# A change to a kernel

A Trainium2 kernel in Tile. Each change is traced through the code before it is run; then its result is given, and at the end why.

## The inputs

From the reference program:

~~~python
kernel_name = 'mk_cond_seq_d2_seqx_r2_c563f6'
~~~

The reference program's inputs, by name, type and shape:

~~~text
x: float32 [8, 512, 512]
cond_2048: float32 [8, 1024]
mask_BxSx1_fk1: float32 [8, 512, 1]
mask_BxS_ff1: float32 [8, 512]
L0_cond_ln_w: float32 [512]
L0_cond_ln_b: float32 [512]
L0_cond_Wq: float32 [512, 512]
L0_cond_bq: float32 [512]
L0_cond_Wk: float32 [512, 512]
L0_cond_bk: float32 [512]
L0_cond_Wv: float32 [512, 512]
L0_cond_bv: float32 [512]
L0_cond_W_emb: float32 [1024, 1024]
L0_cond_b_emb: float32 [1024]
L0_cond_ln2_w: float32 [512]
L0_cond_ln2_b: float32 [512]
L0_cond_W_out: float32 [512, 512]
L0_cond_b_out: float32 [512]
L1_cond_norm_w: float32 [512]
L1_cond_norm_b: float32 [512]
L1_cond_q_w: float32 [512, 512]
L1_cond_q_b: float32 [512]
L1_cond_k_w: float32 [512, 512]
L1_cond_k_b: float32 [512]
L1_cond_v_w: float32 [512, 512]
L1_cond_v_b: float32 [512]
L1_cond_emb_w: float32 [1024, 1024]
L1_cond_emb_b: float32 [1024]
L1_cond_sb_norm_w: float32 [512]
L1_cond_sb_norm_b: float32 [512]
L1_cond_out_w: float32 [512, 512]
L1_cond_out_b: float32 [512]
~~~

## The kernel

This version passes the check below. Parts that the changes do not touch are left out, as marked.

~~~python
from contextlib import ExitStack
from itertools import chain, islice
import concourse.bass as bass
import concourse.tile as tile
from concourse import mybir
from concourse.masks import make_identity
from concourse._compat import with_exitstack
F32 = mybir.dt.float32
F32R = mybir.dt.float32r
AF = mybir.ActivationFunctionType
ALU = mybir.AluOpType
AX = mybir.AxisListType
B, S, D, TE = 8, 512, 512, 1024
P = 128
NC = S // P
ND = D // P
EPS = 1e-5
MASK = 1.0e6
MM = 216
TR = 107
COLS = {"ln_w": 4, "ln_b": 4, "ln2_w": 4, "ln2_b": 4, "b_emb": 8, "mask": 32}
COL = {}
_n = 0
for _l in ("L0", "L1"):
    for _k, _w in COLS.items():
        COL[_l, _k] = _n
        _n += _w
@with_exitstack
def kernel_body(ctx: ExitStack, tc: tile.TileContext, x, cond, mask0, mask1, w0, w1, out):
    nc = tc.nc
    layers = {"L0": w0, "L1": w1}
    masks = {"L0": mask0, "L1": mask1}
    const = ctx.enter_context(tc.tile_pool(name="const", bufs=1))
    wp = ctx.enter_context(tc.tile_pool(name="wp", bufs=1))
    sb = ctx.enter_context(tc.tile_pool(name="sb", bufs=2))
    sm = ctx.enter_context(tc.tile_pool(name="sm", bufs=2))
    ps = ctx.enter_context(tc.tile_pool(name="ps", bufs=2, space=bass.MemoryType.PSUM))
    dr = ctx.enter_context(tc.tile_pool(name="dr", bufs=1, space=bass.MemoryType.DRAM))
    BUFS = {"xc": 4, "xT": 8, "v": 4, "A": 11, "hl": 2, "yT": 4, "y": 3, "stk": 6, "z": 1, "h": 1}
    BUFS.update({"bWq": 1, "bWk": 1, "bWv": 1})
    BANKS = {"mm": 2, "S": 2, "ST": 2, "a": 1, "d": 1}
    def big(tag, name, dtype=F32, shape=(P, 512)):
        return sb.tile(list(shape), dtype, name=name, tag=tag, bufs=BUFS[tag])
    def bank(tag, name, parts=P):
        return ps.tile([parts, 512], F32, name=name, tag=tag, bufs=BANKS[tag])
    def mm_bank(name):
        return bank("mm", name)
    def chunk(i):
        return slice(i * P, (i + 1) * P)
    full = slice(0, 512)
    ident = const.tile([P, P], F32, name="ident")
    make_identity(nc, ident)
    mhalf = const.tile([P, NC], F32, name="mhalf")
    nc.gpsimd.memset(mhalf, -0.5)
    cols = const.tile([P, 112], F32, name="cols")
    def load_cols(l, keys, queue):
        n = sum(COLS[k] for k in keys)
        base = COL[l, keys[0]]
        rows = big("A", f"rows{l}{base}", shape=(n, P))
        for k in keys:
            r = COL[l, k] - base
            if k == "mask":
                src = masks[l].rearrange("b (c p) -> (b c) p", p=P)
            else:
                src = layers[l][k].rearrange("(r c) -> r c", c=P)
            queue.dma_start(rows[r : r + COLS[k], :], src)
        return rows, base, n
    def prep_cols(rows, base, n):
        cps = mm_bank(f"cps{base}")
        nc.tensor.transpose(cps[:, :n], rows, ident[:n, :n])
        nc.vector.tensor_copy(cols[:, base : base + n], cps[:, :n])
    def col(l, k, i):
        c = COL[l, k] + i
        return cols[:, c : c + 1]
    sel8 = const.tile([P, 8], F32, name="sel8")
# ... lines 76 to 78 left out
    eg = const.tile([P, 4, 32], F32, name="eg")
# ... lines 80 to 82 left out
    lows = const.tile([P, 1], F32, name="lows")
    nc.vector.tensor_reduce(lows, ident[:, 1:34:32], AX.X, ALU.add, negate=True)
    mbd = {}
    def load_mask():
        mrow = big("v", "mrow", shape=(2 * B, 512))
        for i, l in enumerate(masks):
            nc.scalar.dma_start(mrow[B * i : B * i + B], masks[l])
        return mrow
    def prep_mask(mrow):
        nc.gpsimd.tensor_scalar(mrow, mrow, -1.0, MASK, ALU.add, ALU.mult)
        mhl = big("hl", "mhl", F32R, (2 * B, 2, 512))
        nc.gpsimd.tensor_scalar(mhl[:, 0, :], mrow, 1.0, 0.0, ALU.mult, ALU.add)
        nc.gpsimd.tensor_tensor(mhl[:, 1, :], mrow, mhl[:, 0, :].bitcast(F32), ALU.subtract)
        d = dr.tile([2 * B, 2, 512], F32, name="mbd")
        nc.gpsimd.dma_start(d, mhl.bitcast(F32))
        mbd["L0"], mbd["L1"] = d[0:B], d[B : 2 * B]
    W = {"L0": {}, "L1": {}}
    def load_w(l, k):
        raw = big("stk", f"raw{l}{k}", shape=(P, ND, 512))
        for j in range(ND):
            nc.sync.dma_start(raw[:, j, :], layers[l][k][chunk(j), :])
        W[l]["raw" + k] = raw
    def split_w(l, k):
        raw = W[l]["raw" + k]
        W[l][k] = ([], [])
        for j in range(ND):
            hi = wp.tile([P, 512], F32R, name=f"{l}{k}h{j}", tag=f"{k}h{j}")
            lo = wp.tile([P, 512], F32R, name=f"{l}{k}l{j}", tag=f"{k}l{j}")
# ... lines 111 to 121 left out
    ROW = {"Wq": 0, "Wk": 32}
    def bias_begin(l):
        bf = big("y", f"bf{l}", shape=(64, 512))
        nc.gpsimd.memset(bf, 0.0)
        W[l]["lnb"] = big("y", f"lnb{l}", shape=(P, ND, P))
        W[l]["bf"], W[l]["bps"] = bf, bank("a", f"bps{l}", 64)
    def bias_load(l, keys, queue):
        for k in keys:
            r = ROW[k]
            queue.dma_start(W[l]["bf"][r : r + 2, :], layers[l]["b" + k[1]].partition_broadcast(2))
    def bias_cast(l):
        c = COL[l, "ln_b"]
        nc.vector.tensor_copy(W[l]["lnb"], cols[:, c : c + ND].unsqueeze(2).broadcast_to([P, ND, P]))
    def bias_fold(l, k):
        r = slice(ROW[k], ROW[k] + 32)
        bps, bf = W[l]["bps"], W[l]["bf"]
        for j in range(ND):
            nc.tensor.matmul(
                bps[r, :], W[l]["lnb"][:, j, 0:32], W[l]["raw" + k][:, j, :], start=(j == 0), stop=(j == ND - 1)
            )
        nc.vector.tensor_tensor(bf[r], bps[r], bf[r], ALU.add)
    def load_wide(l, k):
        t = big("b" + k, f"wide{l}{k}")
        nc.sync.dma_start(t, layers[l]["b" + k[1]].partition_broadcast(P))
        W[l]["wide" + k] = t
    def bias_wide(l, k):
        t = W[l]["wide" + k]
        wp_ = bank("d", f"wps{l}{k}")
        for j in range(ND):
            nc.tensor.matmul(
                wp_, W[l]["lnb"][:, j, :], W[l]["raw" + k][:, j, :], start=(j == 0), stop=(j == ND - 1)
            )
        nc.vector.tensor_tensor(t, t, wp_, ALU.add)
    def bias_rows():
        bhl = big("bWk", "bhl", F32R)
        nc.gpsimd.memset(bhl.bitcast(F32), 0.0)
        nc.gpsimd.memset(bhl[96:98].bitcast(F32), 1.0)
        W["L0"]["bhl"] = bhl
    def bias_split():
        r = slice(ROW["Wk"], ROW["Wk"] + 32)
        bf = W["L0"]["bf"]
        bhi = big("y", "bhi", F32R, (64, 512))
        nc.vector.tensor_copy(bhi[r], bf[r])
        nc.vector.scalar_tensor_tensor(
            W["L0"]["bhl"][r], bhi[r].bitcast(F32), lows[r], bf[r], ALU.mult, ALU.add
        )
    def bias_cols(l):
        bt = bank("S", "bt")
        bf = W[l]["bf"]
        for g in range(4):
            nc.tensor.transpose(bt[:, 64 * g : 64 * g + 64], bf[:, chunk(g)], ident[:64, :64])
        bc = const.tile([P, 4, 2], F32, name="bcol")
        nc.vector.tensor_copy(bc, bt[:, 0:256].rearrange("p (g c e) -> p g c e", g=4, c=2)[:, :, :, 0])
        W[l]["bcol"] = bc
    def load_bo(l):
        bo = const.tile([P, 512], F32, name=f"bo{l}", tag="bo")
        nc.sync.dma_start(bo, layers[l]["bo"].partition_broadcast(P))
        W[l]["bo"] = bo
    silT = const.tile([P, 8, 32], F32, name="silT")
    def prep_cond():
        cs = big("hl", "cs", shape=(B, TE))
        th = big("hl", "th", shape=(B, TE))
        nc.sync.dma_start(cs, cond)
        nc.gpsimd.tensor_scalar(cs, cs, 0.5, 0.0, ALU.mult, ALU.add)
        nc.scalar.activation(th, cs, AF.Tanh)
        nc.vector.scalar_tensor_tensor(cs, th, 1.0, cs, ALU.add, ALU.mult)
        cp = mm_bank("cp")
        for kb in range(8):
            nc.tensor.transpose(cp[:, 8 * kb : 8 * kb + 8], cs[:, chunk(kb)], ident[:8, :8])
        nc.gpsimd.memset(silT, 0.0)
        nc.vector.tensor_copy(silT[:, :, 0:8], cp[:, 0:64].rearrange("p (k b) -> p k b", k=8))
    def load_emb(l, queue):
        W[l]["we"] = []
        for h in range(2):
            for t in range(2):
                raw = big("stk", f"we{l}{h}{t}", shape=(P, 4, 512))
                load = queue.dma_start(
                    raw,
                    layers[l]["W_emb"][512 * t : 512 * t + 512, 512 * h : 512 * h + 512].rearrange(
                        "(k p) e -> p k e", p=P
                    ),
                )
                tc.keep_in_program_order(load)
                W[l]["we"].append(raw)
    def prep_emb(l):
        ssb = []
        for h in range(2):
            ep = mm_bank(f"ep{l}{h}")
            for t in range(2):
                raw = W[l]["we"][2 * h + t]
                for cg in range(4):
                    nc.tensor.matmul(
                        ep[32 * cg : 32 * cg + 32, :], silT[:, 4 * t + cg, :], raw[:, cg, :],
                        start=(t == 0), stop=(t == 1),
                    )
                yield 4 * MM
            ev = big("y", f"ev{l}{h}")
            nc.vector.tensor_copy(ev, ep)
            sp = mm_bank(f"sp{l}{h}")
            for j in range(ND):
                nc.tensor.matmul(sp[:, 8 * j : 8 * j + 8], ev[:, chunk(j)], sel8, start=True, stop=True)
                yield 2 * MM
            t = const.tile([P, ND, 8], F32, name=f"emb{l}{h}")
            for j in range(ND):
                nc.vector.tensor_scalar(
                    t[:, j, :], sp[:, 8 * j : 8 * j + 8], col(l, "b_emb", 4 * h + j), None, ALU.add
                )
            ssb.append(t)
        sc = const.tile([P, ND, 8], F32, name=f"sc{l}")
        sh = const.tile([P, ND, 8], F32, name=f"sh{l}")
        nc.vector.tensor_scalar(ssb[0], ssb[0], 1.0, None, ALU.add)
        for j in range(ND):
            nc.vector.tensor_scalar(sc[:, j, :], ssb[0][:, j, :], col(l, "ln2_w", j), None, ALU.mult)
            nc.vector.scalar_tensor_tensor(
                sh[:, j, :], ssb[0][:, j, :], col(l, "ln2_b", j), ssb[1][:, j, :], ALU.mult, ALU.add
            )
        for t in (sc, sh):
            nc.vector.tensor_scalar(t, t, 0.5, None, ALU.mult)
        W[l]["sc"], W[l]["sh"] = sc, sh
    def normalize(srcs, tag, dve=False):
        s, n = tag[0], len(srcs)
        mv = sm.tile([P, NC, 2], F32, name=f"mv{tag}", tag="mv" + s)
        for c in range(n):
            st = sm.tile([P, 6], F32, name=f"st{tag}{c}", tag="st" + s)
            nc.vector.bn_stats(st, srcs[c])
            nc.vector.bn_aggr(mv[:, c, :], st)
        ve = sm.tile([P, NC], F32, name=f"ve{tag}", tag="ve" + s)
        nc.gpsimd.tensor_scalar(ve[:, :n], mv[:, :n, 1], 1.0, EPS, ALU.mult, ALU.add)
        rstd = sm.tile([P, NC], F32, name=f"rs{tag}", tag="rs" + s)
        nc.gpsimd.tensor_tensor(rstd[:, :n], ve[:, :n], mhalf[:, :n], ALU.pow)
        if not dve:
            nm = sm.tile([P, NC], F32, name=f"nm{tag}", tag="nm" + s)
            nc.gpsimd.tensor_scalar(nm[:, :n], mv[:, :n, 0], -1.0, 0.0, ALU.mult, ALU.add)
        for c in range(n):
            if dve:
                nc.vector.tensor_scalar(
                    srcs[c], srcs[c], mv[:, c, 0:1], rstd[:, c : c + 1], ALU.subtract, ALU.mult
                )
                continue
            nc.gpsimd.tensor_scalar(
                srcs[c], srcs[c], nm[:, c : c + 1], rstd[:, c : c + 1], ALU.add, ALU.mult
            )
    st = {}
    def load_x(l, b, src, dve=False):
        xs = []
        for c in range(NC):
            xt = big("xc", f"x{l}{b}{c}")
            nc.sync.dma_start(xt, src[chunk(c), :])
            xs.append(xt)
        normalize(xs, f"f{l}{b}", dve)
        st[l, "xs", b] = xs
    def behind(first, after):
        tc.add_manual_dep(
            first.ins, after.ins.name,
            mybir.DependencyInfo(mybir.DependencyClass.NoSync, mybir.DependencyReason.DATA),
            reason="burst",
        )
    def run(gen):
        for _ in gen:
            pass
    def mix(a, b, na, nb):
        a, b = iter(a), iter(b)
        live = [True, True]
        while any(live):
            for i, (g, n) in enumerate(((a, na), (b, nb))):
                for _ in range(n):
                    c = next(g, None)
                    if c is None:
                        live[i] = False
                        break
                    yield c
    def pair(l, b, name):
        if l == "L1" or (name == "x" and b % 2 == 0):
            return lambda j: [big("xT", f"{name}{p}{l}{b}{j}", F32R) for p in "hl"]
        blocks = [big("stk", f"{name}{p}{l}{b}", F32R, (P, ND, 512)) for p in "hl"]
        return lambda j: [t[:, j, :] for t in blocks]
    def transpose_x(l, b, tag="mm"):
        xs = st.pop((l, "xs", b))
        hi, lo = [], []
# ... lines 301 to 311 left out
        st[l, "xT", b] = (hi, lo)
    def project(pt, left, right, lsl, rsl, extra=None):
        n = 3 * ND + (extra is not None)
        i = 0
# ... lines 316 to 322 left out
        if extra is not None:
            nc.tensor.matmul(pt, extra[0], extra[1], start=False, stop=True)
            yield MM
    def values(l, b):
        vs = st[l, "v", b] = []
        for c in range(NC):
            vp = mm_bank(f"vp{l}{b}{c}")
            yield from project(vp, st[l, "xT", b], W[l]["Wv"], chunk(c), full)
            t = big("v", f"v{l}{b}{c}")
            m = col(l, "mask", 4 * b + c)
            nc.scalar.activation(t, vp, AF.Copy, scale=m)
            nc.vector.scalar_tensor_tensor(t, W[l]["wideWv"], m, t, ALU.mult, ALU.add)
            vs.append(t)
    def hidden(l, b, tag="mm"):
        ys = st.pop((l, "ys", b))
        sc, sh = W[l]["sc"], W[l]["sh"]
        hh, hl = [], []
# ... lines 340 to 357 left out
    def output(l, b, res, dst, chunks=range(NC), per=NC, tag="y"):
        h = st[l, "h", b]
        for c in chunks:
            xr = big(tag, f"xr{l}{b}{c}")
            nc.sync.dma_start(xr, res[chunk(c), :])
            (nc.vector if per < NC else nc.gpsimd).tensor_tensor(xr, xr, W[l]["bo"], ALU.add)
            op = mm_bank(f"op{l}{b}{c}")
            yield from project(op, h[c // per], W[l]["Wo"], chunk(c % per), full)
            nc.vector.tensor_tensor(xr, xr, op, ALU.add)
            nc.sync.dma_start(dst[chunk(c), :], xr)
    x1 = [dr.tile([S, D], F32, name=f"x1_{b}") for b in range(B)]
    def l0_k(b):
# ... lines 370 to 373 left out
        ks = sm.tile([P, 4], F32, name=f"ks{b}", tag="ks")
        ke = []
        for i in range(4):
            kp = mm_bank(f"kp{b}{i}")
            yield from project(kp, W["L0"]["Wk"], st["L0", "xT", b], chunk(i), full, (W["L0"]["bhl"][:, chunk(i)], kr))
            nm = sm.tile([P, 1], F32, name=f"km{b}{i}", tag="km")
# ... lines 380 to 383 left out
        rk = sm.tile([P, 4], F32, name=f"rk{b}", tag="rk")
        nc.vector.reciprocal(rk, ks)
        st["ke", b], st["rk", b] = ke, rk
    def l0_kn(b):
        ke = st.pop(("ke", b))
        kn = []
        for c in range(NC):
            tp = bank("S", f"kt{b}{c}")
            for i in range(4):
                nc.tensor.transpose(tp[:, chunk(i)], ke[i][:, chunk(c)], ident)
                yield TR
            t = big("A", f"kn{b}{c}")
            nc.scalar.copy(t, tp)
            kn.append(t)
        st["kn", b] = kn
    def l0_att(b):
        kn, vs, rk = st.pop(("kn", b)), st.pop(("L0", "v", b)), st.pop(("rk", b))
        at = bank("a", f"at{b}")
        for i in range(4):
            for c in range(NC):
                for u in range(2):
                    h = slice(P * i + 64 * u, P * i + 64 * u + 64)
                    nc.tensor.matmul(
                        at[64 * u : 64 * u + 64, 64 * i : 64 * i + 64],
                        kn[c][:, h],
                        vs[c][:, h],
                        start=(c == 0),
                        stop=(c == NC - 1),
                    )
        ab = big("hl", f"ab{b}", shape=(P, 4, 130))
        nc.gpsimd.memset(ab, 0.0)
        nc.gpsimd.memset(ab[0:64, :, 128:129], 1.0)
        nc.gpsimd.memset(ab[64:128, :, 129:130], 1.0)
        at4 = at[:, 0:256].rearrange("p (i e) -> p i e", i=4)
        for u in range(2):
            r = slice(64 * u, 64 * u + 64)
            nc.vector.tensor_tensor(
                ab[r, :, r], at4[r], rk[r].unsqueeze(2).broadcast_to([64, 4, 64]), ALU.mult
            )
        st["ab", b] = ab
    def l0_q(b):
        qe = []
        for c in range(NC):
            qp = mm_bank(f"qp{b}{c}")
            yield from project(qp, st["L0", "xT", b], W["L0"]["Wq"], chunk(c), full)
            t = big("A", f"qe{b}{c}")
            t3 = t.rearrange("p (h d) -> p h d", h=8)
            nc.vector.tensor_tensor(t, qp, W["L0"]["wideWq"], ALU.add)
            qm = sm.tile([P, 8], F32, name=f"qm{b}{c}", tag="qm")
            nc.vector.tensor_reduce(qm, t3, AX.X, ALU.max)
# ... lines 434 to 437 left out
    def l0_y(b):
        qe, ab = st.pop(("qe", b)), st.pop(("ab", b))
# ... lines 440 to 449 left out
        for c in range(NC):
            y = big("xc", f"yL0{b}{c}")
            for hf in range(2):
# ... lines 453 to 460 left out
                rd = sm.tile([P, 2, 2], F32, name=f"rd{b}{c}{hf}", tag="rd")
                nc.vector.reciprocal(rd, y3[:, :, 128:130])
                nc.vector.tensor_tensor(
                    y[:, 256 * hf : 256 * hf + 256].rearrange("p (u h d) -> p u h d", u=2, h=2),
                    y3[:, :, 0:128].rearrange("p u (h d) -> p u h d", h=2),
                    rd.unsqueeze(3).broadcast_to([P, 2, 2, 64]),
                    ALU.mult,
                )
            ys.append(y)
        normalize(ys, f"bL0{b}")
        st["L0", "ys", b] = ys
    qst, kst = [], []
    kc = const.tile([8, 4], F32, name="kc")
    nc.vector.tensor_reduce(kc, ident[0:8, 0:8].rearrange("p (j t) -> p j t", t=2), AX.X, ALU.add)
    def l1_init(i):
        q = big("stk", f"qst{i}", F32R, (106, 4, 512))
        k = big("stk", f"kst{i}", F32R, (106, 4, 512))
        nc.gpsimd.memset(q[96:98].bitcast(F32), 1.0)
        for j in range(4):
            t = big("y", f"kc{i}{j}", F32R, (8, 512))
            nc.vector.tensor_copy(t, kc[:, j : j + 1].broadcast_to([8, 512]))
            nc.sync.dma_start(k[98:106, j, :].bitcast(F32), t.bitcast(F32))
        qst.append(q)
        kst.append(k)
    def l1_qk(G):
        b, g = divmod(G, 4)
        for k, bi in (("Wk", 1), ("Wq", 0)):
            pp = mm_bank(f"pp{k}{G}")
            yield from project(pp, W["L1"][k], st["L1", "xT", b], chunk(g), full)
            hl = big("hl", f"hl{k}{G}", F32R, (P, 2, 512))
            bias = W["L1"]["bcol"][:, g, bi : bi + 1]
            nc.scalar.activation(hl[:, 0, :], pp, AF.Identity, bias=bias)
            nc.vector.scalar_tensor_tensor(
                hl[:, 1, :], pp, bias, hl[:, 0, :].bitcast(F32), ALU.add, ALU.subtract
            )
            d = dr.tile([P, 2, 512], F32, name=f"d{k}{G}", tag=f"d{k}", bufs=8)
            nc.sync.dma_start(d, hl.bitcast(F32))
            st["d", k, G] = d
    def l1_stack(G):
        for k, stack, order in (("Wk", kst, (0, 0, 1)), ("Wq", qst, (0, 1, 0))):
            d = st.pop(("d", k, G)).rearrange("(j p) o n -> o p j n", j=4)
            for i, o in enumerate(order):
                nc.sync.dma_start(stack[G % 3][32 * i : 32 * i + 32].bitcast(F32), d[o])
            if k == "Wk":
                nc.sync.dma_start(
                    kst[G % 3][96:98].bitcast(F32),
                    mbd["L1"][G // 4].unsqueeze(1).broadcast_to([2, 4, 512]),
                )
    def l1_max(G):
        q, k = qst[G % 3], kst[G % 3]
        nm = sm.tile([P, NC, 4], F32, name=f"nm{G}", tag="nm4")
        for c in range(NC):
            for j in range(4):
                if c or j:
                    yield
                sp = bank("S", f"s{G}{c}{j}")
                nc.tensor.matmul(sp, q[0:98, j, chunk(c)], k[0:98, j, :], start=True, stop=True)
                nc.vector.tensor_reduce(nm[:, c, j : j + 1], sp, AX.X, ALU.max, negate=True)
        yield
        mi = sm.tile([P, NC, 4, 2], F32R, name=f"mi{G}", tag="mi")
        nc.vector.tensor_copy(mi[:, :, :, 0], nm)
        nc.vector.tensor_tensor(mi[:, :, :, 1], nm, mi[:, :, :, 0].bitcast(F32), ALU.subtract)
        mp = bank("S", f"mp{G}", 8)
        for c in range(NC):
            nc.tensor.transpose(mp[:, chunk(c)], mi[:, c].bitcast(F32).rearrange("p j t -> p (j t)"), ident)
        aux = big("z", f"aux{G}", F32R, (8, 512))
        nc.scalar.copy(aux, mp)
        nc.sync.dma_start(
            q[98:106].bitcast(F32), aux.bitcast(F32).unsqueeze(1).broadcast_to([8, 4, 512])
        )
        yield
    SPARE = {(2, 2): "bWq", (2, 3): "bWk"}
    def l1_att(G):
# ... lines 534 to 538 left out
        st["yp", G] = bank("a", f"yT{G}")
        st["acc", G] = []
        for m in range(NC):
            cur = []
            for j in range(4):
                sp = bank("ST", f"t{G}{m}{j}")
                nc.tensor.matmul(sp, k[:, j, chunk(m)], q[:, j, :], start=True, stop=True)
                e = big(SPARE.get((m, j), "A"), f"e{G}{m}{j}")
                st["exp"] = nc.scalar.activation(e, sp, AF.Exp)
                cur.append(e)
                if j == 1 and m > 0:
                    l1_av(G, m - 1)
                yield
            st["e", G, m] = cur
    def l1_av(G, m):
        b, g = divmod(G, 4)
        gates = [st["exp"]]
        if m == 0 and G > 0:
            gates.append(l1_den(G - 1))
        while len(st["L1", "v", b]) <= m:
            st["need"]()
        es, yp = st.pop(("e", G, m)), st["yp", G]
        with tc.high_priority():
            for j in range(4):
                h = 4 * g + j
                mm = nc.tensor.matmul(
                    yp[32 * j : 32 * j + 32, :],
                    st["L1", "v", b][m][:, 32 * h : 32 * h + 32],
                    es[j],
                    start=(m == 0),
                    stop=(m == NC - 1),
                )
                for gate in gates:
                    behind(mm, gate)
        acc = st["acc", G]
        if m == 0:
            acc.extend(es)
        else:
            for j in range(4):
                eng = nc.vector if G == 4 * B - 1 or m == NC - 1 or (m == NC - 2 and j < 2) else nc.gpsimd
                st["sum", G] = eng.tensor_tensor(acc[j], acc[j], es[j], ALU.add)
        if m == NC - 1:
            t = big("yT", f"yTs{G}")
            nc.scalar.copy(t, st.pop(("yp", G)))
            st["yT", b].append(t)
    def l1_den(G):
        b, g = divmod(G, 4)
        den = st["den", b]
        acc = st.pop(("acc", G))
        with tc.high_priority():
            for j in range(4):
                mm = nc.tensor.matmul(
                    den[32 * j : 32 * j + 32, :], eg[:, g, :], acc[j], start=(g == 0), stop=(g == 3)
                )
                behind(mm, st.get("exp"))
                behind(mm, st["sum", G])
        return mm
    def l1_rden(b, tag="mm"):
        dn = big("y", f"dn{b}")
        nc.scalar.copy(dn, st.pop(("den", b)))
        dp = bank(tag, f"dp{b}")
        for c in range(NC):
            nc.tensor.transpose(dp[:, chunk(c)], dn[:, chunk(c)], ident)
            yield TR
        rd = sm.tile([P, NC, 4, 4], F32, name=f"rdd{b}", tag="rdd")
        d4 = dp.rearrange("p (c j r) -> p c j r", c=4, j=4)
        for c in range(NC):
            nc.vector.reciprocal(rd[:, c].rearrange("p g j -> p j g"), d4[:, c, :, 0:4])
        st["rd", b] = rd
    def l1_y(b, tag="mm", chunks=range(NC), dve=False):
        rd, yT = st["rd", b], st["yT", b]
        ys = []
# ... lines 611 to 653 left out
        hh, hl = (big("stk", f"h{p}{b}h{hf}", F32R, (P, ND, 256)) for p in "hl")
# ... lines 655 to 755 left out
        nxt = transpose_x("L1", 0, "S") if b == B - 1 else transpose_x("L0", b + 1, "S")
# ... lines 757 to 767 left out
    NG = 4 * B
    LEAD, STK = 4, 7
    def behind_front(b):
        if b == 0:
            return
        while ("acc", 4 * b - 1) in st:
            yield 0
        yield from l1_rden(b - 1)
        for half in (range(0, 2), range(2, 4)):
            yield from l1_y(b - 1, chunks=half)
        for c in range(NC):
            yield from l1_tail(b - 1, c)
# ... lines 780 to 793 left out
    for _ in range(LEAD):
        next(maxes)
    TAIL = 36 * TR + 48 * MM
    HEAD = 72 * MM
    NEXT = 16 * TR + 72 * MM
    for b in range(B):
# ... lines 800 to 805 left out
        def step(p):
            c = next(p[0], None)
            if not c:
                return False
            p[4] += c
            return True
        def pump(i):
            go = True
            while go:
                go = False
                for p in plan:
                    due = p[3] * min(1.0, max(0.0, (i + 1 - p[1]) / (p[2] - p[1])))
                    if p[4] < due and step(p):
                        go = True
        def need():
            for p in reversed(plan):
                if step(p):
                    return
            raise AssertionError("nothing left")
        st["need"] = need
        for g in range(4):
            G = 4 * b + g
# ... lines 828 to 839 left out
        if b < B - 1:
            for p in plan:
                while step(p):
                    pass
    l1_av(NG - 1, NC - 1)
    l1_den(NG - 1)
    b = B - 1
    run(l1_rden(b, "ST"))
    rest = plan[0][0]
    halves = (range(0, 2), range(2, 4))
    for half in halves:
        run(l1_y(b, "ST", half, True))
    for u in range(2):
        run(l1_hidden_half(b, u))
    run(rest)
    for half in halves:
        run(output("L1", b, x1[b], out[b], half, 2, "v"))
_L0 = (("ln_w", "ln_w"), ("ln_b", "ln_b"), ("Wq", "Wq"), ("bq", "bq"), ("Wk", "Wk"), ("bk", "bk"),
       ("Wv", "Wv"), ("bv", "bv"), ("W_emb", "W_emb"), ("b_emb", "b_emb"), ("ln2_w", "ln2_w"),
       ("ln2_b", "ln2_b"), ("Wo", "W_out"), ("bo", "b_out"))
_L1 = (("ln_w", "norm_w"), ("ln_b", "norm_b"), ("Wq", "q_w"), ("bq", "q_b"), ("Wk", "k_w"), ("bk", "k_b"),
       ("Wv", "v_w"), ("bv", "v_b"), ("W_emb", "emb_w"), ("b_emb", "emb_b"), ("ln2_w", "sb_norm_w"),
       ("ln2_b", "sb_norm_b"), ("Wo", "out_w"), ("bo", "out_b"))
def kernel(**inputs):
    import numpy as _np
    import concourse.bacc as _bacc
    import concourse.tile as _tile
    from concourse import mybir as _mybir
    from concourse.bass_utils import run_bass_kernel_spmd as _run
    nc = _bacc.Bacc("TRN2", target_bir_lowering=False, num_devices=1)
    arrays = {}
    def arg(name, shape=None):
        a = _np.ascontiguousarray(inputs[name])
        if shape is not None:
            a = a.reshape(shape)
        arrays[f"in_{name}"] = a
        return nc.dram_tensor(f"in_{name}", a.shape, _mybir.dt.from_np(a.dtype), kind="ExternalInput").ap()
    x = arg("x")
    cond = arg("cond_2048")
# ... lines 879 to 882 left out
    out = nc.dram_tensor("out_0", (B, S, D), F32, kind="ExternalOutput").ap()
# ... lines 884 to 888 left out
~~~

## The check

Each version is built for the chip and then run in the instruction-level simulator with its race detector on. The run must end, and the outputs must be finite and agree with the reference within bounds. A version can fail by a data race, a semaphore race, a deadlock, NaN or inf, wrong values, a read of memory that it has not written, or a refusal by the build. The simulator fills memory that was never written with NaN and refuses most reads of bytes that still belong to an earlier tile. Tile gives a tile its slot at its first write; tiles of one tag take their slots in the order in which the code first writes them, while other ready work may be reordered; a deadlock over slots is found when the kernel is built.

## Change 1, to the kernel above

~~~diff
--- before.py
+++ after.py
@@ -1,5 +1,8 @@
-from contextlib import ExitStack
+import heapq
+import re
+from contextlib import ExitStack, contextmanager
 from itertools import chain, islice
+import numpy as np
 import concourse.bass as bass
 import concourse.tile as tile
 from concourse import mybir
@@ -25,22 +28,340 @@
     for _k, _w in COLS.items():
         COL[_l, _k] = _n
         _n += _w
+ENGINES = {"tensor": "PE", "vector": "DVE", "scalar": "ACT", "gpsimd": "POOL", "sync": "SP"}
+_INDEX = {}
+def _index(shape):
+    if shape not in _INDEX:
+        _INDEX[shape] = np.arange(int(np.prod(shape))).reshape(shape)
+    return _INDEX[shape]
+def _rearranged(a, pattern, sizes):
+    left, right = (
+        [g.split() for g in re.findall(r"\(([^)]*)\)|(\S+)", side) for g in [g[0] or g[1]]]
+        for side in pattern.split("->")
+    )
+    dims = {}
+    for g, n in zip(left, a.shape):
+        known = 1
+        for k in g:
+            if k in sizes:
+                dims[k] = sizes[k]
+                known *= sizes[k]
+        for k in g:
+            if k not in sizes:
+                dims[k] = n // known
+    flat = [k for g in left for k in g]
+    a = a.reshape([dims[k] for k in flat])
+    a = a.transpose([flat.index(k) for g in right for k in g])
+    return a.reshape([int(np.prod([dims[k] for k in g])) for g in right])
+class Tile:
+    def __init__(self, pool, tag, shape, dtype, name):
+        self.pool, self.tag, self.shape, self.dtype, self.name = pool, tag, tuple(shape), dtype, name
+        self.slot, self.ap, self.seen, self.left, self.end = None, None, [], 0, 0.0
+        self.view = View(self, (), _index(self.shape), dtype)
+    def root(self):
+        if self.tag in self.pool.mixed:
+            if self.ap is None:
+                tag = f"{self.tag}_{self.slot}"
+                self.ap = self.pool.pool.tile(list(self.shape), self.dtype, name=self.name, tag=tag, bufs=1)
+            return self.ap
+        phys = self.pool.home[self.tag][self.slot or 0]
+        if self.pool.dram:
+            return phys
+        n, rest = self.shape[0], self.shape[1:]
+        ap = phys[0:n, 0 : int(np.prod(rest))]
+        if len(rest) > 1:
+            names = "abcd"[: len(rest)]
+            ap = ap.rearrange(f"p ({' '.join(names)}) -> p {' '.join(names)}", **dict(zip(names, rest)))
+        return ap
+class View:
+    def __init__(self, tile, chain, at, dtype):
+        self.tile, self.chain, self.at, self.dtype, self.shape = tile, chain, at, dtype, at.shape
+    def _then(self, what, args, kw, at, dtype=None):
+        return View(self.tile, self.chain + ((what, args, kw),), at, dtype or self.dtype)
+    def __getitem__(self, i):
+        return self._then("__getitem__", (i,), {}, self.at[i])
+    def rearrange(self, pattern, **sizes):
+        return self._then("rearrange", (pattern,), sizes, _rearranged(self.at, pattern, sizes))
+    def bitcast(self, dtype):
+        return self._then("bitcast", (dtype,), {}, self.at, dtype)
+    def unsqueeze(self, d):
+        return self._then("unsqueeze", (d,), {}, np.expand_dims(self.at, d))
+    def broadcast_to(self, shape):
+        return self._then("broadcast_to", (shape,), {}, np.broadcast_to(self.at, shape))
+    def box(self):
+        row = int(np.prod(self.tile.shape[1:]))
+        p, c = self.at // row, self.at % row
+        return int(p.min()), int(p.max()), int(c.min()), int(c.max())
+    def real(self):
+        ap = self.tile.root()
+        for what, args, kw in self.chain:
+            ap = getattr(ap, what)(*args, **kw)
+        return ap
+class Pool:
+    def __init__(self, order, pool, dram=False, psum=False, each=1, mixed=()):
+        self.order, self.pool, self.dram, self.psum = order, pool, dram, psum
+        self.mixed, self.each, self.bufs, self.tiles, self.home = mixed, each, {}, {}, {}
+    def tile(self, shape, dtype, name, tag=None, bufs=None):
+        tag = name if self.dram else tag or name
+        t = Tile(self, tag, shape, dtype, name)
+        self.bufs[tag] = max(bufs or self.each, self.bufs.get(tag, 0))
+        t.place = len(self.tiles.setdefault(tag, []))
+        self.tiles[tag].append(t)
+        return t.view
+    def build(self):
+        for tag, tiles in self.tiles.items():
+            if tag in self.mixed:
+                continue
+            kind = tiles[0].dtype
+            assert all(t.dtype == kind for t in tiles), tag
+            if self.dram:
+                self.home[tag] = [self.pool.tile(list(tiles[0].shape), kind, name=tag)]
+                continue
+            parts = max(t.shape[0] for t in tiles)
+            width = max(int(np.prod(t.shape[1:])) for t in tiles)
+            slots = {t.slot for t in tiles}
+            self.home[tag] = {
+                i: self.pool.tile([parts, width], kind, name=f"{tag}_{i}", tag=f"{tag}_{i}", bufs=1) for i in slots
+            }
+class Op:
+    __slots__ = (
+        "seq", "engines", "calls", "takes", "late", "deps", "users", "waits", "tiles", "fresh",
+        "ready", "start", "end", "engine", "bytes", "key",
+    )
+LINK = {"PE": 55.0, "ACT": 36.0, "DVE": 36.0, "POOL": 90.0, "SP": 60.0}
+WEIGHTS = 110.0
+DMA_ISSUE, DMA_LAND, DMA_RATE = 560.0, 1700.0, 330.0
+class Order:
+    def __init__(self, tc):
+        self.tc, self.ops, self.pools, self.group, self.hold = tc, [], [], None, []
+        self.either, self.key = None, None
+        for name in ENGINES:
+            setattr(self, name, _Engine(self, name))
+    def pool(self, pool, **kind):
+        self.pools.append(Pool(self, pool, **kind))
+        return self.pools[-1]
+    @contextmanager
+    def together(self, takes):
+        self.group = []
+        yield
+        calls, self.group = self.group, None
+        self.add("tensor", calls, takes, 130.0)
+    @contextmanager
+    def on(self, *engines):
+        self.either = engines
+        yield
+        self.either = None
+    def call(self, name, method, args, kw):
+        if self.group is not None:
+            self.group.append((method, args, kw))
+            return
+        if method == "dma_start":
+            n = 4 * int(np.prod(args[0].shape))
+            self.add(name, [(method, args, kw)], {name: DMA_ISSUE}, None, n)
+            return
+        names = self.either or (name,)
+        takes = {k: _takes(ENGINES[k], method, args, kw) for k in names}
+        self.add(name, [(method, args, kw)], takes, 200.0 if name == "tensor" else 0.0)
+    def add(self, name, calls, takes, late, nbytes=0):
+        if not isinstance(takes, dict):
+            takes = {name: takes}
+        o = Op()
+        o.seq, o.calls, o.late, o.bytes = len(self.ops), calls, late, nbytes
+        o.takes = {ENGINES[k]: (k, v) for k, v in takes.items()}
+        o.deps, o.users, o.tiles, o.fresh = set(), [], [], []
+        o.start = o.end = o.engine = None
+        o.key = o.seq if self.key is None else self.key
+        for t in self.hold:
+            self.touch(o, t, None, True)
+        self.hold = []
+        for method, args, kw in calls:
+            outs, ins = [args[0]], list(args[1:])
+            for k, v in kw.items():
+                (outs if k == "accum_out" else ins).append(v)
+            for v in ins:
+                if isinstance(v, View):
+                    self.touch(o, v.tile, v.box(), False)
+            for v in outs:
+                if isinstance(v, View):
+                    self.touch(o, v.tile, v.box(), True)
+        self.ops.append(o)
+    def touch(self, o, t, box, write):
+        if t not in o.tiles:
+            o.tiles.append(t)
+            if not t.left:
+                o.fresh.append(t)
+            t.left += 1
+        if box is None:
+            return
+        kept = []
+        for p, b, w in t.seen:
+            if p is o:
+                kept.append((p, b, w))
+                continue
+            hit = b[0] <= box[1] and box[0] <= b[1] and b[2] <= box[3] and box[2] <= b[3]
+            if hit and (write or w):
+                o.deps.add(p)
+            inside = box[0] <= b[0] and b[1] <= box[1] and box[2] <= b[2] and b[3] <= box[3]
+            if not (write and hit and inside):
+                kept.append((p, b, w))
+        kept.append((o, box, write))
+        t.seen = kept
+    def place(self):
+        now = {e: 0.0 for e in ENGINES.values()}
+        ready = {e: [] for e in now}
+        later = {e: [] for e in now}
+        slots = {}
+        dma = 0.0
+        for p in self.pools:
+            for tag in p.tiles:
+                n = len(p.tiles[tag]) if p.dram else p.bufs[tag]
+                slots[p, tag] = [[(0.0, i) for i in range(n)], 0, {}]
+        for o in self.ops:
+            o.waits = len(o.deps)
+            for d in o.deps:
+                d.users.append(o)
+        def offer(o):
+            asked = {}
+            for t in o.fresh:
+                room = slots[t.pool, t.tag]
+                n = asked.get((t.pool, t.tag), 0)
+                if t.place != room[1] + n or len(room[0]) <= n:
+                    room[2][room[1] if t.place == room[1] + n else t.place] = o
+                    return
+                asked[t.pool, t.tag] = n + 1
+            at = 0.0
+            for t in o.fresh:
+                room = slots[t.pool, t.tag]
+                free, t.slot = heapq.heappop(room[0])
+                room[1] += 1
+                at = max(at, free)
+            for d in o.deps:
+                if d.late is not None and d.engine in o.takes:
+                    at = max(at, d.end - d.late)
+                else:
+                    at = max(at, d.end + max(LINK[e] for e in o.takes))
+            o.ready = at
+            for e in o.takes:
+                heapq.heappush(later[e], (at, o.seq, o))
+            for t in o.fresh:
+                room = slots[t.pool, t.tag]
+                nxt = room[2].pop(room[1], None)
+                if nxt is not None:
+                    offer(nxt)
+        for o in self.ops:
+            if not o.waits:
+                offer(o)
+        done = 0
+        while done < len(self.ops):
+            best = None
+            for e in now:
+                while later[e] and later[e][0][0] <= now[e]:
+                    _, _, o = heapq.heappop(later[e])
+                    if o.start is None:
+                        heapq.heappush(ready[e], (o.key, o.seq, o))
+                while ready[e] and ready[e][0][2].start is not None:
+                    heapq.heappop(ready[e])
+                while later[e] and later[e][0][2].start is not None:
+                    heapq.heappop(later[e])
+                if ready[e]:
+                    at, o = now[e], ready[e][0][2]
+                elif later[e]:
+                    at = later[e][0][0]
+                    o = min((x for x in later[e] if x[0] <= at and x[2].start is None), key=lambda x: x[2].key)[2]
+                else:
+                    continue
+                if best is None or at < best[0]:
+                    best = (at, e, o)
+            assert best, "nothing can be placed"
+            at, e, o = best
+            o.engine, o.start = e, at
+            takes = o.takes[e][1]
+            if e == "PE" and at > now[e] + 1.0:
+                o.start += WEIGHTS
+                at = o.start
+            now[e] = at + takes
+            if o.late is None:
+                dma = max(dma, now[e]) + o.bytes / DMA_RATE
+                o.end = dma + DMA_LAND
+            else:
+                o.end = at + takes + o.late
+            done += 1
+            for t in o.tiles:
+                t.left -= 1
+                t.end = max(t.end, o.end)
+                if not t.left:
+                    room = slots[t.pool, t.tag]
+                    heapq.heappush(room[0], (t.end + 60.0, t.slot))
+                    nxt = room[2].pop(room[1], None)
+                    if nxt is not None:
+                        offer(nxt)
+            for u in o.users:
+                u.waits -= 1
+                if not u.waits:
+                    offer(u)
+        return max(o.end for o in self.ops)
+    def issue(self, nc):
+        for p in self.pools:
+            p.build()
+        with self.tc.manual_schedule():
+            for o in sorted(self.ops, key=lambda o: (o.start, o.seq)):
+                engine = getattr(nc, o.takes[o.engine][0])
+                for method, args, kw in o.calls:
+                    args = [a.real() if isinstance(a, View) else a for a in args]
+                    kw = {k: v.real() if isinstance(v, View) else v for k, v in kw.items()}
+                    getattr(engine, method)(*args, **kw)
+class _Engine:
+    def __init__(self, order, name):
+        self.order, self.name = order, name
+    def __getattr__(self, method):
+        return lambda *args, **kw: self.order.call(self.name, method, args, kw)
+def _takes(engine, method, args, kw):
+    out = args[0]
+    n = int(np.prod(out.shape[1:]))
+    ins = [a for a in args[1:] if isinstance(a, View) or hasattr(a, "shape")]
+    n = max([n] + [int(np.prod(a.shape[1:])) for a in ins]) if engine != "PE" else n
+    if engine == "PE":
+        if method == "transpose":
+            return 108.0 if n > 32 else 62.0
+        return max(62.0, n * (0.447 if args[1].dtype == F32R else 1.668))
+    if engine == "ACT":
+        t = 178.0 + 0.82 * n
+        extra = sum(hasattr(kw.get(k), "shape") for k in ("bias", "scale"))
+        return t + 93.0 * extra + (195.0 if "accum_out" in kw else 0.0)
+    if engine == "DVE":
+        if n < 64:
+            return 200.0
+        t = 150.0 + 1.045 * n
+        if method == "scalar_tensor_tensor":
+            t += 65.0
+        if method == "tensor_tensor" and not any(isinstance(a, View) and a.tile.pool.psum for a in ins):
+            t += 135.0
+        return t
+    if engine == "POOL":
+        if n < 64:
+            return 1020.0 if ALU.pow in args else 195.0
+        return {"tensor_tensor": 2.66, "tensor_scalar": 1.6}.get(method, 1.03) * n
+    raise KeyError(engine)
 @with_exitstack
 def kernel_body(ctx: ExitStack, tc: tile.TileContext, x, cond, mask0, mask1, w0, w1, out):
-    nc = tc.nc
+    real, order = tc.nc, Order(tc)
+    nc = order
     layers = {"L0": w0, "L1": w1}
     masks = {"L0": mask0, "L1": mask1}
-    const = ctx.enter_context(tc.tile_pool(name="const", bufs=1))
-    wp = ctx.enter_context(tc.tile_pool(name="wp", bufs=1))
-    sb = ctx.enter_context(tc.tile_pool(name="sb", bufs=2))
-    sm = ctx.enter_context(tc.tile_pool(name="sm", bufs=2))
-    ps = ctx.enter_context(tc.tile_pool(name="ps", bufs=2, space=bass.MemoryType.PSUM))
-    dr = ctx.enter_context(tc.tile_pool(name="dr", bufs=1, space=bass.MemoryType.DRAM))
+    const = order.pool(ctx.enter_context(tc.tile_pool(name="const", bufs=1)))
+    wp = order.pool(ctx.enter_context(tc.tile_pool(name="wp", bufs=1)))
+    sb = order.pool(ctx.enter_context(tc.tile_pool(name="sb", bufs=2)), mixed=("stk",))
+    sm = order.pool(ctx.enter_context(tc.tile_pool(name="sm", bufs=2)), each=2)
+    ps = order.pool(ctx.enter_context(tc.tile_pool(name="ps", bufs=2, space=bass.MemoryType.PSUM)), psum=True)
+    dr = order.pool(ctx.enter_context(tc.tile_pool(name="dr", bufs=1, space=bass.MemoryType.DRAM)), dram=True)
     BUFS = {"xc": 4, "xT": 8, "v": 4, "A": 11, "hl": 2, "yT": 4, "y": 3, "stk": 6, "z": 1, "h": 1}
     BUFS.update({"bWq": 1, "bWk": 1, "bWv": 1})
     BANKS = {"mm": 2, "S": 2, "ST": 2, "a": 1, "d": 1}
     def big(tag, name, dtype=F32, shape=(P, 512)):
-        return sb.tile(list(shape), dtype, name=name, tag=tag, bufs=BUFS[tag])
+        t = sb.tile(list(shape), dtype, name=name, tag=tag, bufs=BUFS[tag])
+        if tag == "stk":
+            nc.gpsimd.memset(t[:, 0, 0:1].bitcast(F32), 0.0)
+        return t
     def bank(tag, name, parts=P):
         return ps.tile([parts, 512], F32, name=name, tag=tag, bufs=BANKS[tag])
     def mm_bank(name):
@@ -48,8 +369,9 @@
     def chunk(i):
         return slice(i * P, (i + 1) * P)
     full = slice(0, 512)
-    ident = const.tile([P, P], F32, name="ident")
-    make_identity(nc, ident)
+    fixed = ctx.enter_context(tc.tile_pool(name="fixed", bufs=1))
+    ident = fixed.tile([P, P], F32, name="ident")
+    make_identity(real, ident)
     mhalf = const.tile([P, NC], F32, name="mhalf")
     nc.gpsimd.memset(mhalf, -0.5)
     cols = const.tile([P, 112], F32, name="cols")
@@ -153,14 +475,14 @@
             )
         nc.vector.tensor_tensor(t, t, wp_, ALU.add)
     def bias_rows():
-        bhl = big("bWk", "bhl", F32R)
+        bhl = big("h", "bhl", F32R)
         nc.gpsimd.memset(bhl.bitcast(F32), 0.0)
         nc.gpsimd.memset(bhl[96:98].bitcast(F32), 1.0)
         W["L0"]["bhl"] = bhl
     def bias_split():
         r = slice(ROW["Wk"], ROW["Wk"] + 32)
         bf = W["L0"]["bf"]
-        bhi = big("y", "bhi", F32R, (64, 512))
+        bhi = big("y", "bhi", shape=(64, 512)).bitcast(F32R)
         nc.vector.tensor_copy(bhi[r], bf[r])
         nc.vector.scalar_tensor_tensor(
             W["L0"]["bhl"][r], bhi[r].bitcast(F32), lows[r], bf[r], ALU.mult, ALU.add
@@ -179,15 +501,16 @@
         W[l]["bo"] = bo
     silT = const.tile([P, 8, 32], F32, name="silT")
     def prep_cond():
-        cs = big("hl", "cs", shape=(B, TE))
-        th = big("hl", "th", shape=(B, TE))
-        nc.sync.dma_start(cs, cond)
-        nc.gpsimd.tensor_scalar(cs, cs, 0.5, 0.0, ALU.mult, ALU.add)
-        nc.scalar.activation(th, cs, AF.Tanh)
-        nc.vector.scalar_tensor_tensor(cs, th, 1.0, cs, ALU.add, ALU.mult)
         cp = mm_bank("cp")
-        for kb in range(8):
-            nc.tensor.transpose(cp[:, 8 * kb : 8 * kb + 8], cs[:, chunk(kb)], ident[:8, :8])
+        for t in range(2):
+            cs, th = (big("A", f"{n}{t}", shape=(B, 512)) for n in ("cs", "th"))
+            nc.sync.dma_start(cs, cond[:, 512 * t : 512 * t + 512])
+            nc.gpsimd.tensor_scalar(cs, cs, 0.5, 0.0, ALU.mult, ALU.add)
+            nc.scalar.activation(th, cs, AF.Tanh)
+            nc.vector.scalar_tensor_tensor(cs, th, 1.0, cs, ALU.add, ALU.mult)
+            for kb in range(4):
+                at = 8 * (4 * t + kb)
+                nc.tensor.transpose(cp[:, at : at + 8], cs[:, chunk(kb)], ident[:8, :8])
         nc.gpsimd.memset(silT, 0.0)
         nc.vector.tensor_copy(silT[:, :, 0:8], cp[:, 0:64].rearrange("p (k b) -> p k b", k=8))
     def load_emb(l, queue):
@@ -195,13 +518,12 @@
         for h in range(2):
             for t in range(2):
                 raw = big("stk", f"we{l}{h}{t}", shape=(P, 4, 512))
-                load = queue.dma_start(
+                queue.dma_start(
                     raw,
                     layers[l]["W_emb"][512 * t : 512 * t + 512, 512 * h : 512 * h + 512].rearrange(
                         "(k p) e -> p k e", p=P
                     ),
                 )
-                tc.keep_in_program_order(load)
                 W[l]["we"].append(raw)
     def prep_emb(l):
         ssb = []
@@ -270,12 +592,6 @@
             xs.append(xt)
         normalize(xs, f"f{l}{b}", dve)
         st[l, "xs", b] = xs
-    def behind(first, after):
-        tc.add_manual_dep(
-            first.ins, after.ins.name,
-            mybir.DependencyInfo(mybir.DependencyClass.NoSync, mybir.DependencyReason.DATA),
-            reason="burst",
-        )
     def run(gen):
         for _ in gen:
             pass
@@ -410,7 +726,7 @@
                         start=(c == 0),
                         stop=(c == NC - 1),
                     )
-        ab = big("hl", f"ab{b}", shape=(P, 4, 130))
+        ab = big("bWk", f"ab{b}", shape=(P, 4, 130))
         nc.gpsimd.memset(ab, 0.0)
         nc.gpsimd.memset(ab[0:64, :, 128:129], 1.0)
         nc.gpsimd.memset(ab[64:128, :, 129:130], 1.0)
@@ -477,9 +793,9 @@
         k = big("stk", f"kst{i}", F32R, (106, 4, 512))
         nc.gpsimd.memset(q[96:98].bitcast(F32), 1.0)
         for j in range(4):
-            t = big("y", f"kc{i}{j}", F32R, (8, 512))
-            nc.vector.tensor_copy(t, kc[:, j : j + 1].broadcast_to([8, 512]))
-            nc.sync.dma_start(k[98:106, j, :].bitcast(F32), t.bitcast(F32))
+            t = big("y", f"kc{i}{j}", shape=(8, 512))
+            nc.vector.tensor_copy(t.bitcast(F32R), kc[:, j : j + 1].broadcast_to([8, 512]))
+            nc.sync.dma_start(k[98:106, j, :].bitcast(F32), t)
         qst.append(q)
         kst.append(k)
     def l1_qk(G):
@@ -493,7 +809,7 @@
             nc.vector.scalar_tensor_tensor(
                 hl[:, 1, :], pp, bias, hl[:, 0, :].bitcast(F32), ALU.add, ALU.subtract
             )
-            d = dr.tile([P, 2, 512], F32, name=f"d{k}{G}", tag=f"d{k}", bufs=8)
+            d = dr.tile([P, 2, 512], F32, name=f"d{k}{G}")
             nc.sync.dma_start(d, hl.bitcast(F32))
             st["d", k, G] = d
     def l1_stack(G):
@@ -523,10 +839,10 @@
         mp = bank("S", f"mp{G}", 8)
         for c in range(NC):
             nc.tensor.transpose(mp[:, chunk(c)], mi[:, c].bitcast(F32).rearrange("p j t -> p (j t)"), ident)
-        aux = big("z", f"aux{G}", F32R, (8, 512))
-        nc.scalar.copy(aux, mp)
+        aux = big("z", f"aux{G}", shape=(8, 512))
+        nc.scalar.copy(aux.bitcast(F32R), mp)
         nc.sync.dma_start(
-            q[98:106].bitcast(F32), aux.bitcast(F32).unsqueeze(1).broadcast_to([8, 4, 512])
+            q[98:106].bitcast(F32), aux.unsqueeze(1).broadcast_to([8, 4, 512])
         )
         yield
     SPARE = {(2, 2): "bWq", (2, 3): "bWk"}
@@ -544,7 +860,7 @@
                 sp = bank("ST", f"t{G}{m}{j}")
                 nc.tensor.matmul(sp, k[:, j, chunk(m)], q[:, j, :], start=True, stop=True)
                 e = big(SPARE.get((m, j), "A"), f"e{G}{m}{j}")
-                st["exp"] = nc.scalar.activation(e, sp, AF.Exp)
+                nc.scalar.activation(e, sp, AF.Exp)
                 cur.append(e)
                 if j == 1 and m > 0:
                     l1_av(G, m - 1)
@@ -552,31 +868,28 @@
             st["e", G, m] = cur
     def l1_av(G, m):
         b, g = divmod(G, 4)
-        gates = [st["exp"]]
         if m == 0 and G > 0:
-            gates.append(l1_den(G - 1))
+            l1_den(G - 1)
         while len(st["L1", "v", b]) <= m:
             st["need"]()
         es, yp = st.pop(("e", G, m)), st["yp", G]
-        with tc.high_priority():
+        with order.together(985.0):
             for j in range(4):
                 h = 4 * g + j
-                mm = nc.tensor.matmul(
+                nc.tensor.matmul(
                     yp[32 * j : 32 * j + 32, :],
                     st["L1", "v", b][m][:, 32 * h : 32 * h + 32],
                     es[j],
                     start=(m == 0),
                     stop=(m == NC - 1),
                 )
-                for gate in gates:
-                    behind(mm, gate)
         acc = st["acc", G]
         if m == 0:
             acc.extend(es)
         else:
             for j in range(4):
-                eng = nc.vector if G == 4 * B - 1 or m == NC - 1 or (m == NC - 2 and j < 2) else nc.gpsimd
-                st["sum", G] = eng.tensor_tensor(acc[j], acc[j], es[j], ALU.add)
+                with order.on("gpsimd", "vector"):
+                    nc.gpsimd.tensor_tensor(acc[j], acc[j], es[j], ALU.add)
         if m == NC - 1:
             t = big("yT", f"yTs{G}")
             nc.scalar.copy(t, st.pop(("yp", G)))
@@ -585,14 +898,11 @@
         b, g = divmod(G, 4)
         den = st["den", b]
         acc = st.pop(("acc", G))
-        with tc.high_priority():
+        with order.together(900.0):
             for j in range(4):
-                mm = nc.tensor.matmul(
+                nc.tensor.matmul(
                     den[32 * j : 32 * j + 32, :], eg[:, g, :], acc[j], start=(g == 0), stop=(g == 3)
                 )
-                behind(mm, st.get("exp"))
-                behind(mm, st["sum", G])
-        return mm
     def l1_rden(b, tag="mm"):
         dn = big("y", f"dn{b}")
         nc.scalar.copy(dn, st.pop(("den", b)))
@@ -854,6 +1164,8 @@
     run(rest)
     for half in halves:
         run(output("L1", b, x1[b], out[b], half, 2, "v"))
+    order.place()
+    order.issue(real)
 _L0 = (("ln_w", "ln_w"), ("ln_b", "ln_b"), ("Wq", "Wq"), ("bq", "bq"), ("Wk", "Wk"), ("bk", "bk"),
        ("Wv", "Wv"), ("bv", "bv"), ("W_emb", "W_emb"), ("b_emb", "b_emb"), ("ln2_w", "ln2_w"),
        ("ln2_b", "ln2_b"), ("Wo", "W_out"), ("bo", "b_out"))
~~~

### Trace

**Step 1. The hunks in order.**
- Imports: `heapq`, `re`, `contextmanager`, `numpy`.
- New recorder: `Tile`, `View`, `Pool`, `Op`, `Order`. Calls become `Op`s, `place()` simulates a schedule and gives slots, and `issue()` replays the calls under `tc.manual_schedule()`, sorted by `(o.start, o.seq)`.
- `kernel_body`: pools are wrapped. `stk` is `mixed`, every other tag gets one lasting tile per slot.
- `big`: each `stk` tile first gets a one-column gpsimd memset.
- `ident` goes into a real pool, `fixed`.
- `bhl` moves from `bWk` to `h`; `ab` from `hl` to `bWk`; `bhi`, `kc`, `aux` become F32 tiles with F32R views.
- `prep_cond` is split into two halves in tag `A`.
- `keep_in_program_order`, `behind` and the priorities go; matmul quartets go into `order.together`.
- DRAM tiles `d{k}{G}` lose their shared tag with 8 buffers.
- The sums in `l1_av` may go to gpsimd or vector.
- The end calls `order.place()` and `order.issue(real)`.

**Step 2. Dtypes.** `build` asserts one dtype per unmixed tag. In `y`, `bf`, `lnb`, `ev`, `dn`, `bhi` and `kc` are F32. In `hl`, `mhl` and `hl{k}{G}` are F32R. `ab`, in `bWk`, shares with the F32 `e` tiles. `h` holds `bhl` as F32R; its other users, if any, are in left-out lines. Nothing printed breaks the assert.

**Step 3. Space.** `ab` is 4 * 130 * 4 = 2080 bytes in a slot that was 2048, so 32 bytes more. `hl` keeps its 4096 bytes. `stk` stays at six slots of 8192 bytes. `z` is unchanged. PSUM is 2 + 2 + 2 + 1 + 1 = 8 banks, as before. Growth is negligible.

**Step 4. `prep_cond`.** Trip t=0 writes `cp` columns 0 to 31 (at = 0, 8, 16, 24). Trip t=1 writes 32 to 63. The copy reads 0:64, all written. The tanh operands cover halves 0:512 and 512:1024 of `cond`. Values are unchanged.

**Step 5. Do overlaps by bounding box lose an order?** `touch` adds `o.deps.add(p)` when boxes meet and one side writes. It drops an older record only if `write and hit and inside`; the newer op then depends on the older. For `mi[:, :, :, 0]` and `mi[:, :, :, 1]` the boxes meet, which adds a harmless edge. A dependent's start is at least its producer's start plus `takes`, and ties go to the smaller `seq`. So overlapping accesses are replayed in recorded order.

**Step 6. Who takes a slot?** In `touch`:
`if not t.left: o.fresh.append(t)` and then `t.left += 1`.
Only the first recorded op of a tile has it in `fresh`. In `offer`, the wait for a free slot loops over `o.fresh` alone. Every other op on that tile is held only by `o.deps`, which come from meeting boxes. Question: can a later op miss the first op's box, and so run ahead of the slot?

**Step 7. A weight tile.** `load_w` creates `raw` of (128, 4, 512). The first op is the memset of `t[:, 0, 0:1]`, with box partitions 0 to 127 and column 0.
- j=0: the DMA into `raw[:, 0, :]` has columns 0 to 511. It meets column 0, so it depends on the memset.
- j=1: columns 512 to 1023. No meeting with column 0 or with j=0. Its source `layers[l][k][chunk(1), :]` is a kernel input, not a `View`. `deps` is empty and `fresh` is empty.
- j=3, the last: columns 1536 to 2047, likewise empty.

The loop `for o in self.ops: if not o.waits: offer(o)` therefore offers j=1..3 of every weight of both layers with `at = 0.0`.

**Step 8. Does another line hold them?** `self.hold` would touch a tile early, but it passes box `None` and returns before `seen` is changed. No printed line fills it: it is only set to `[]`. The key is `o.seq`, which is only a priority. In `place` an engine with anything in `ready[e]` takes it at `now[e]`. SP holds `x` loads that wait on four `xc` slots, stack DMAs that wait on `d`, and output stores that wait on compute. Whenever all lower-numbered SP ops are waiting, SP picks a later weight's j=1. The removed waits of Tile's own first-write rule are not replaced for these ops.

**Step 9. How many tiles share `stk`?** Each layer's weights take one tile per `load_w`; `load_emb` takes four per layer; `qst` and `kst` take three each if `G % 3` is served. The printed uses of `Wq`, `Wk`, `Wv` and `Wo` give eight weights, so about 22 tiles before the blocks of `pair`. The slot count is six. Weight tiles beyond the sixth must wait for a release, while their j=1..3 loads do not. The exact call order lies in left-out lines, but reuse of slots is forced by the count.

**Step 10. What does the replay do?** By the end of `place` the late tile B has a slot, say s, that A owned earlier. `issue` reaches B's j=1 DMA, with a small `start`, while A has loads, splits or matmuls still to come. `root()` makes B with `tag=f"stk_{s}"`, `bufs=1`. B's first write in the replay is this DMA, not the memset. B needs A released, and A's release depends on all of A's accessors, which stand later in the fixed order. Some of them are SP loads or depend on SP loads queued behind B's DMA. SP waits on A, and A's users wait on SP. If instead B is first written before A appears, A's memset waits for B's release, whose readers come later: the same cycle. Manual order forbids moving around it.

**Step 11. The same gap in unmixed tags.** In `l0_kn`, `tp[:, chunk(1)]` misses the box of `tp[:, chunk(0)]` and needs only `ke[1]`. In `prep_emb`, `ep[32:64]` misses `ep[0:32]`. `at` has regions of its own. There the slot is one lasting tile, so such an op could be replayed before an older logical tile's ops in that slot. Tile would order the bytes as replayed and the older data would be overwritten: wrong values. That would show only when run; the `stk` cycle is met while building.

**Step 12. The remaining places.** `together(985.0)` makes one op, so its four matmuls share the slot claim correctly. The engine choice for sums is legal: `acc` and `es` are SBUF tiles. gpsimd gets no PSUM operand here. Unique DRAM tiles have no reuse. `ident` is real and is made before the replay.

**Step 13. Weighing.** The dependency-free j=1..3 loads of late weights, with a claim on the slot made only by the memset, are the strongest fault. They are offered at time 0 and SP has idle gaps in a kernel this long. The forecast is a deadlock over `stk` slots found at the build, with overwritten PSUM or SBUF tiles (wrong values), or a read of a displaced tile, as the next possibilities.

Verdict before the run: it deadlocks (chance of passing: 14 in 100).

### Result

The version deadlocked.

~~~text
DeadlockException: Deadlock detected!
Tile xhL01_509 (needed by I-510, InstMemset from kernel.py::312) is waiting for a slot of tag 'stk_3' of pool 'sb' (bufs=1); all of that tag's slots are held by rawL1Wk_442.
Tile rawL1Wq_470 (needed by I-471, InstDMACopy from kernel.py::312) is waiting for a slot of tag 'stk_4' of pool 'sb' (bufs=1); all of that tag's slots are held by weL000_324.
If the tiles on a line above must be live at the same time, raise bufs= for their tag or give some of them another tag.
  line 1196, in kernel: with _tile.TileContext(nc) as tc:
~~~

## Trying a fix

Steps 6, 7 and 10 found this. `rawL1Wq_470` is first written in `stk_4` by an `InstDMACopy`, not by its memset, while `weL000_324` holds the slot; `xhL01_509` waits likewise on `rawL1Wk_442` in `stk_3`. Every access must follow its tile's claiming op. Step 11's PSUM accesses also need bank order.

~~~diff
--- before.py
+++ after.py
@@ -191,7 +191,12 @@
             if not t.left:
                 o.fresh.append(t)
+                t.first = o
+            else:
+                o.deps.add(t.first)
             t.left += 1
         if box is None:
             return
+        if t.pool.psum:
+            box = (0, P - 1, 0, 511)
         kept = []
         for p, b, w in t.seen:
~~~

No access can be planned before the op that waits for the slot, so each slot's tiles are replayed one after another. The whole-bank box also keeps `at`'s groups in `l0_att` apart: a later `start=True` could clear the bits of an open group. The edges all follow recorded order. The risks are a cycle between claims in `place`, which would end in "nothing can be placed", and a fault in the replay that the deadlock hid, such as wrong values. A pass is somewhat more likely than not. Chance of passing: 66 in 100.

The patched version passed the check.

The pass confirms that the claim edge, together with the bank rule, lets the build end and the values agree, on the simulator and not on a chip. It cures the fault for the check. Neither edit was run alone, so the danger to `at`'s groups is not proven. The bank box orders more than it must: the quarters of `ep` lie in separate quadrants and the transposes into `tp` accumulate nothing, so these accesses of step 11 needed the claim edge only, not bank order. In the message only `rawL1Wq_470` is asked for by a load; `xhL01_509` is asked for by its memset, the claiming op, which `rawL1Wk_442` keeps out. The printed code shows no further place to mend.

## Why change 1 failed

The rule that decides the case comes from the printed code: a slot is claimed by one op, so each other op on that tile has to be planned after it, whether or not their regions meet. Edges drawn from meeting boxes supply that only where the boxes meet. The recorded program order is no guard either, since `key` is only a priority and `issue` replays by `start`.

In the kernel before the change, Tile gave the slots itself and chose the order, so a load into any part of a tile waited for the slot's release.

The PSUM edit rests on another rule, which the Trainium skill's page "PSUM — Partial Sum Buffer" gives: a first matmul of a group clears the written-bits of its whole bank in the quadrants that it writes. No run showed that fault.

On a chip. The build stops while the instructions are being ordered, so no program exists and nothing reaches a chip.

On a chip. The build stops while the instructions are being ordered, so no program exists and nothing reaches a chip.

The trace in hindsight. Steps 6 and 7 decided it and hold, and so does step 10's point that a load, not the memset, can be the first write in the replay. The result settles that slot reuse occurs and that the build reports it. Step 9's call order, and step 10's claim that some of A's users queue behind B's load on SP, rested on left-out lines or a guess; the message does not name those users. Step 11's second danger, in lasting-slot tags, was not seen in the failing version, whose build stopped first; the patched version lacks it, since `t.first` binds every later op on a tile.

To carry over. When a hand-written scheduler replaces Tile's ordering, check that every op on a tile, not only the first recorded one, depends on the op that claims the slot, above all writes to regions which a small claiming write does not overlap.
